# A change to a kernel

A Trainium2 kernel in raw Bass. Each change is traced through the code before it is run; then its result is given, and at the end why.

## The inputs

The reference program's inputs, by name, type and shape:

~~~text
L0_attn_x: float32 [32, 512, 256]
L0_attn_W_in: float32 [1024, 256]
L0_attn_conv_w: float32 [512, 1, 4]
L0_attn_conv_b: float32 [512]
L0_attn_W_x: float32 [129, 512]
L0_attn_A_log: float32 [64]
L0_attn_D: float32 [512]
L0_attn_W_out: float32 [256, 512]
L0_ffn_gate_w: float32 [256, 8]
L0_ffn_gate_b: float32 [8]
L0_ffn_expert_w: float32 [8, 256, 256]
L0_ffn_expert_b: float32 [8, 256]
~~~

## The kernel

This version passes the check below. Parts that the changes do not touch are left out, as marked.

~~~python
from contextlib import ExitStack
import numpy as np
import concourse.bass as bass
from concourse import mybir
P = 128
F32 = mybir.dt.float32
F32R = mybir.dt.float32r
BF16 = mybir.dt.bfloat16
I32 = mybir.dt.int32
U8 = mybir.dt.uint8
ALU = mybir.AluOpType
ACT = mybir.ActivationFunctionType
AX = mybir.AxisListType
EPS = 1e-5
L = 512
DM = 256
DI = 512
DS = 64
DC = 4
E = 8
KB = L // P
QB = 2 * KB
KD = DM // P
CD = DI // P
LEVELS = 7
MAPS = LEVELS + 2
XS_W = DM + 1
NO_TOKEN = 1 << 20
PROJ = 2 * KD + 4 * CD
STAGE_B, STAGE_C = 21, 12
STAGE = STAGE_B + STAGE_C
B_LOGIT, B_BC, B_CT, B_LGT, B_BT, B_EXP, B_RANK = 0, 2, 5, 6, 7, 8, 20
C_TRA, C_XA, C_XB, C_TRB = 21, 25, 27, 29
LEV = 2 * LEVELS
YOUT = 2 * CD + 4
SOFTPLUS = 14
ROUTE = 10
KX = 4
TILE_RING = 8
TURN_AHEAD = 3
UNITS = [(0, 0, 0), (0, 0, 1), (0, 1, 1), (0, 1, 0), (0, 2, 0), (0, 2, 1), (0, 3, 1), (0, 3, 0),
         (1, 0, 0), (1, 0, 1), (1, 1, 1), (1, 1, 0), (1, 2, 0), (1, 2, 1), (1, 3, 0), (1, 3, 1)]
LAG = 2
X_UNIT = [UNITS.index((v // CD, v % CD, 0)) for v in range(2 * CD)]
OF_KIND = [sum(1 for w in UNITS[:u + 1] if w[2] == UNITS[u][2]) for u in range(4 * CD)]
TURNS = 2 * KD
DONE = TURNS + 2 * CD
def shape_constants():
    t = np.arange(P)
    smap = np.zeros((P, MAPS, P), np.float32)
    mask = np.zeros((P, LEVELS, P // 2), np.float32)
    src, dst = t[:, None], t[None, :]
    for l in range(LEVELS):
        h = 1 << l
# ... lines 55 to 63 left out
    code = np.tile(E - np.arange(E, dtype=np.float32), QB)
    reset = np.tile((np.arange(QB) > 0).astype(np.float32), E)
    return smap.reshape(P, -1), mask.reshape(P, -1), ident, upper, code, reset
class Pair:
    def __init__(self, i, off):
        self.i, self.off, self.par = i, off, off % 2
    def plus(self, d):
        return Pair(self.i, self.off + d)
    def count(self, per, k):
        return self.i * (2 * per) + (self.off * per + k)
    def visits(self, per, k=0):
        return self.i * per + (self.off // 2 * per + k)
def after(eng, sem, value):
    if not isinstance(value, int) or value > 0:
        eng.wait_ge(sem, value)
def pass_waits(eng, sem):
    eng.sem_inc(sem, 1)
class Chain:
    def __init__(self, eng, sem, pair, per):
        self.eng, self.sem, self.pair, self.per, self.k = eng, sem, pair, per, 0
    def did(self, ins):
        ins.then_inc(self.sem, 1)
        self.k += 1
    def last(self):
        after(self.eng, self.sem, self.pair.count(self.per, self.k))
def mamba_moe(nc, x, w_in, w_x, w_out, conv, a_row, gate_w, gate_b, ew, eb, smap, mask, ident_d, upper_d,
              rows_d, out):
    T = x.shape[0]
    NPAIR = T // (P * QB)
    CAP = T + P
    DUMMY = E * CAP
    NR = DUMMY + P
    NT = T // P + E
    assert NPAIR % 2 == 0 and NPAIR >= 6 and NT % TILE_RING == 0
    xs_dram = nc.dram_tensor("xs_dram", [NR, XS_W], F32, kind="Internal").ap()
    rs_dram = nc.dram_tensor("rs_dram", [NR, DM], F32, kind="Internal").ap()
    x_pair = x.rearrange("(n q p) d -> n p q d", p=P, q=QB)
    with ExitStack() as ctx:
        def sb(name, shape, dt=F32):
            return ctx.enter_context(nc.sbuf_tensor(name, shape, dt))
        def sb_two(name, shape, other, other_shape):
            at = nc.sbuf_base
            return sb(name, shape), nc.alloc_sbuf_tensor_at(other, other_shape, F32R, offset=at)
        def sem(name):
            return ctx.enter_context(nc.semaphore(name))
        def banks(name):
            return [ctx.enter_context(nc.psum_tensor(f"{name}{i}", [P, 512], F32)) for i in range(2)]
        xn = [sb(f"xn{i}", [P, QB, XS_W]) for i in range(2)]
        stats = sb("stats", [P, QB, 6])
        mv = sb("mv", [P, QB, 2])
# ... lines 114 to 135 left out
        res = sb("res", [P, QB, DM])
# ... lines 137 to 158 left out
        ident = sb("ident", [P, P])
        rows = sb("rows", [P, rows_d.shape[1]])
        upper = sb("upper", [P, P], BF16)
        ones = sb("ones", [P, P], BF16)
# ... lines 163 to 170 left out
        tile_no = rows[:, 152:152 + NT]
        pad_row = rows[:, 152 + NT:160 + NT]
        gm_flat, fac_flat = (v[:, :, :].rearrange("p a n -> p (a n)") for v in (gm, fac))
        w_stage = gm_flat[:, 0:KD * 2 * DI].rearrange("p (k n) -> p k n", k=KD)
        g_stage = gm_flat[:, KD * 2 * DI:KD * (2 * DI + E)].rearrange("p (k n) -> p k n", k=KD)
        wo_stage = gm_flat[:, KD * (2 * DI + E):KD * (2 * DI + E) + CD * DM].rearrange("p (c n) -> p c n", c=CD)
        up_stage, smap_stage = fac_flat[:, 0:P], fac_flat[:, P:P + MAPS * P]
        mask_stage = fac_flat[:, 2 * P + MAPS * P:2 * P + MAPS * P + LEVELS * P // 2]
        small_loaded, win_loaded, large_loaded, win_split, large_ready, pool_consts = map(
            sem, ("small_loaded", "win_loaded", "large_loaded", "win_split", "large_ready", "pool_consts"))
        x_loaded = [sem(f"x_loaded{i}") for i in range(2)]
        xs_sent = [sem(f"xs_sent{i}") for i in range(2)]
        rs_sent = [sem(f"rs_sent{i}") for i in range(2)]
        res_loaded = sem("res_loaded")
        ln_stats, ln_mv, var_ready, rstd_ready, xn_ready = map(
            sem, ("ln_stats", "ln_mv", "var_ready", "rstd_ready", "xn_ready"))
        proj_full, proj_done, hi_ready = map(sem, ("proj_full", "proj_done", "hi_ready"))
        tap_ready, conv_step, z_done, xc_ready = map(sem, ("tap_ready", "conv_step", "z_done", "xc_ready"))
        stage_full, stage_copied = map(sem, ("stage_full", "stage_copied"))
        level_full, level_done, gm_cleared = map(sem, ("level_full", "level_done", "gm_cleared"))
        yout_full, yout_done, gated = map(sem, ("yout_full", "yout_done", "gated"))
        softplus_step, exp_ready, dta_ready, split_ready = map(
            sem, ("softplus_step", "exp_ready", "dta_ready", "split_ready"))
        bdt_ready, bdtc_ready, diag_ready, kq_ready, kx_step = map(
            sem, ("bdt_ready", "bdtc_ready", "diag_ready", "kq_ready", "kx_step"))
        route_step, counted, pos_ready = map(sem, ("route_step", "counted", "pos_ready"))
        free_early = gz[0][:, :, :, :].rearrange("p a b n -> p (a b n)")
        free_late = xc[1][:, :, :, :].rearrange("p a b n -> p (a b n)")
        ew_sb = xc[0][:, :, :, :].rearrange("p a b n -> p (a b n)")
        eb_sb = free_early[:, 0:E * DM]
        tmp = [free_early[:, E * DM + r * NT:E * DM + (r + 1) * NT] for r in range(7)]
        zero = free_early[:, E * DM + 7 * NT:E * DM + 7 * NT + XS_W]
        xs_t = [xn[0][:, r, :] for r in range(TILE_RING)]
        rs_t = [free_late[:, r * DM:(r + 1) * DM] for r in range(TILE_RING)]
        xt_t = [free_late[:, (TILE_RING + r) * DM:(TILE_RING + r + 1) * DM] for r in range(4)]
        prod = yout_bank + level_bank
        turned = proj_bank + stage_bank
        tok_i = [pos[0][:, r:r + 1] for r in range(TILE_RING)]
        signal = sb("signal", [1, 8])
        pad_i = sb("pad_i", [P, E], I32)
        tile_i = sb("tile_i", [1, 3 * NT], I32)
        cnt_i = sb("cnt_i", [P, E], I32)
        table_step, table_ready, pads_ready, pads_sent = map(
            sem, ("table_step", "table_ready", "pads_ready", "pads_sent"))
        ew_loaded = sem("ew_loaded")
        wout_split, y_gated, y_high = map(sem, ("wout_split", "y_gated", "y_high"))
        dve_passed, pool_passed = map(sem, ("dve_passed", "pool_passed"))
        a_exp = sem("a_exp")
        xs_got = [sem(f"xs_got{r}") for r in range(TILE_RING)]
        rs_got = [sem(f"rs_got{r}") for r in range(TILE_RING)]
        out_sent = [sem(f"out_sent{r}") for r in range(TILE_RING)]
        t_turned, t_copied, t_product, t_biased, t_tok, t_sum = map(
            sem, ("t_turned", "t_copied", "t_product", "t_biased", "t_tok", "t_sum"))
        def of_tiles(engine, first, most):
            return nc.values_load_multi_w_load_instructions(tile_i[0:1, bass.ds(first, TILE_RING)], engines=[engine],
                                                            min_val=0, max_val=most)[1]
        def of_tile(engine, at, most):
            return nc.values_load_multi_w_load_instructions(tile_i[0:1, at:at + 1], engines=[engine],
                                                            min_val=0, max_val=most)[1][0]
        block = ctx.enter_context(nc.Block())
        def blk(ap, ab, j):
            return ap[:, :, ab, j * P:(j + 1) * P]
        @block.sync
        def _(sp_eng):
            sp_eng.dma_start(xn[0][:, :, 0:DM], x_pair[0]).then_inc(x_loaded[0], 16)
            small = [(ident[:, :], ident_d), (rows[:, :], rows_d), (a_neg[:, :], a_row), (gb[:, :], gate_b),
                     (convs[:, :, :], conv.rearrange("(c p) n -> p c n", p=P)),
                     (g_stage, gate_w.rearrange("(k p) n -> p k n", p=P))]
            for dst, src in small:
                sp_eng.dma_start(dst, src).then_inc(small_loaded, 16)
            sp_eng.dma_start(w_stage, w_in.rearrange("(k p) n -> p k n", p=P)).then_inc(win_loaded, 16)
            large = [(wx[:, :, :], w_x.rearrange("(c p) n -> p c n", p=P)),
                     (wo_stage, w_out.rearrange("(c p) n -> p c n", p=P)),
                     (up_stage, upper_d), (smap_stage, smap), (mask_stage, mask)]
            for dst, src in large:
                sp_eng.dma_start(dst, src).then_inc(large_loaded, 16)
            sp_eng.dma_start(xn[1][:, :, 0:DM], x_pair[1]).then_inc(x_loaded[1], 16)
            sp_eng.dma_start(res[:, :, :], x_pair[0]).then_inc(res_loaded, 16)
            def pair_loads(n):
                nxt = n.plus(2)
                after(sp_eng, xs_sent[n.par], n.visits(16 * QB, 16 * QB))
                sp_eng.dma_start(xn[n.par][:, :, 0:DM], x_pair[nxt.i * 2 + nxt.off]).then_inc(x_loaded[n.par], 16)
                after(sp_eng, rs_sent[n.par], n.visits(16 * QB, 16 * QB))
                sp_eng.dma_start(res[:, :, :], x_pair[n.i * 2 + n.off + 1]).then_inc(res_loaded, 16)
            with sp_eng.Fori(0, NPAIR // 2 - 1) as i:
                pair_loads(Pair(i, 0))
                pair_loads(Pair(i, 1))
            after(sp_eng, rs_sent[0], 16 * QB * (NPAIR // 2))
            sp_eng.dma_start(res[:, :, :], x_pair[NPAIR - 1]).then_inc(res_loaded, 16)
            sp_eng.wait_ge(yout_done, YOUT * (NPAIR - 1))
            sp_eng.dma_start(ew_sb.rearrange("p (e k n) -> p e k n", e=E, k=KD),
                             ew.rearrange("e (k p) n -> p e k n", p=P)).then_inc(ew_loaded, 16)
            sp_eng.dma_start(eb_sb, eb).then_inc(ew_loaded, 16)
            for par in range(2):
                sp_eng.wait_ge(xs_sent[par], 16 * QB * (NPAIR // 2))
            sp_eng.wait_ge(pads_sent, 32 * (E + 1))
            sp_eng.wait_ge(table_ready, 1)
            def load_xs(row, r):
                sp_eng.dma_start(xs_t[r], xs_dram[bass.ds(row, P), :]).then_inc(xs_got[r], 16)
            def load_rs(row, r):
                sp_eng.dma_start(rs_t[r], rs_dram[bass.ds(row, P), :]).then_inc(rs_got[r], 16)
            row = of_tiles(mybir.EngineType.SP, 0, NR - P)
            for r in range(TILE_RING):
                load_xs(row[r], r)
            for par in range(2):
                sp_eng.wait_ge(rs_sent[par], 16 * QB * (NPAIR // 2))
            for r in range(TILE_RING):
                load_rs(row[r], r)
            with sp_eng.Fori(0, NT // TILE_RING - 1) as i:
                row = of_tiles(mybir.EngineType.SP, i * TILE_RING + TILE_RING, NR - P)
                for r in range(TILE_RING):
                    sp_eng.wait_ge(out_sent[r], i * 16 + 16)
                    load_xs(row[r], r)
                    load_rs(row[r], r)
        @block.tensor
        def _(pe):
            class Use:
                def __init__(self, banks, full, done):
                    self.banks, self.full, self.done = banks, full, done
                def begin(self, pair, per, k):
                    after(pe, self.done, pair.count(per, k - 1))
                    return self.banks[(pair.off * per + k) % 2]
            def proj_begin(m, k):
                at, w = (k - 2, m) if k >= 2 else (k - 2 + PROJ, m.plus(-1))
                u = at - TURNS
                if u >= 0 and UNITS[u][2]:
                    after(pe, z_done, w.count(2 * CD, OF_KIND[u]))
                else:
                    after(pe, proj_done, w.count(DONE, TURNS + OF_KIND[u] if u >= 0 else at + 1))
                return proj_bank[k % 2]
            stage = Use(stage_bank, stage_full, stage_copied)
            level = Use(level_bank, level_full, level_done)
            yout = Use(yout_bank, yout_full, yout_done)
            def turn_x(m, ab, k):
                u = ab * KD + k
# ... lines 306 to 344 left out
            def turn_states(m, u, src):
                ps = stage.begin(m, STAGE, u)
                for j in range(KB):
                    ins = pe.transpose(ps[:, j * P:(j + 1) * P], src[:, 2 * j:2 * j + 2, :], ident[:, :])
                ins.then_inc(stage_full, 1)
# ... lines 350 to 420 left out
            def step(n, do_ab, do_cd):
                m = n.plus(1)
                if do_ab:
                    turn_x(m, 0, 0), turn_x(m, 0, 1)
                if do_cd:
                    for j in range(KB):
                        turn_xc(n, 0, j)
                if do_ab:
                    turn_x(m, 1, 0), turn_x(m, 1, 1)
                for u in range(8):
                    if do_cd and u < LEVELS:
                        score(n, 0, u)
                    if do_ab:
                        project(m, u)
                if do_cd:
                    cross(n, 0), cross(n, 1)
                for u in range(8):
                    if do_ab:
                        project(m, 8 + u)
                    if do_cd and u < LEVELS:
                        score(n, 1, u)
                    if do_cd and u % 2:
                        product_y(n, 0, u // 2)
                if do_cd:
                    for j in range(KB):
                        turn_xc(n, 1, j)
                if do_ab:
                    logits(m, 0), logits(m, 1)
                if do_cd:
                    product_y(n, 1, 0), product_y(n, 1, 1)
                if do_ab:
                    for g in range(3):
                        token_products(m, g)
                if do_cd:
                    product_y(n, 1, 2), product_y(n, 1, 3)
                if do_ab:
                    after(pe, stage_copied, m.count(STAGE, B_BC + 3))
                    turn_states(m, B_CT, bc[:, 1, :, :])
                    turn_logits(m)
                    after(pe, bdt_ready, m.count(1, 1))
                    turn_states(m, B_BT, bdt)
                for e in range(12):
                    if do_ab:
                        exponents(m, e)
                    if do_cd and e % 4 == 3:
                        product_out(n, e // 4)
                if do_ab:
                    rank(m)
                if do_cd:
                    product_out(n, 3)
# ... lines 471 to 481 left out
            def turn_tile(t):
                pe.wait_ge(xs_got[t % TILE_RING], t // TILE_RING * 16 + 16)
                ps, x_t = turned[t % 4], xs_t[t % TILE_RING]
                pe.transpose(ps[:, 0:P], x_t[:, 0:P], ident[:, :])
                pe.transpose(ps[:, P:2 * P], x_t[:, P:2 * P], ident[:, :]).then_inc(t_turned, 1)
            def tile_column(t):
                return of_tile(mybir.EngineType.PE, NT + t, (E - 1) * KD * DM)
            col = [tile_column(t) for t in range(TILE_RING)]
            pe.wait_ge(stage_copied, STAGE * NPAIR)
            for t in range(TURN_AHEAD):
                turn_tile(t)
            for t in range(NT):
                if t + TURN_AHEAD < NT:
                    turn_tile(t + TURN_AHEAD)
                pe.wait_ge(t_copied, t + 1)
                pe.wait_ge(t_sum, t + 1)
                for k in range(KD):
                    ins = pe.matmul(prod[t % 4][:, 0:DM], xt_t[t % 4][:, k * P:(k + 1) * P],
                                    ew_sb[:, bass.ds(col[t % TILE_RING] + k * DM, DM)], start=(k == 0), stop=(k == KD - 1))
                ins.then_inc(t_product, 1)
                if t + TILE_RING < NT:
                    col[t % TILE_RING] = tile_column(t + TILE_RING)
        @block.scalar
        def _(act):
            def staged(pair, k, out_ap, in_ap, fn=ACT.Copy, **kw):
                after(act, stage_full, pair.count(STAGE, k + 1))
                act.activation(out_ap, in_ap, fn, **kw).then_inc(stage_copied, 1)
            def bank(pair, k):
                return stage_bank[(pair.off * STAGE + k) % 2]
            def high_part(m, u):
                after(act, proj_full, m.count(PROJ, u + 1))
                act.activation(xt_hi[:, u % KD, u // KD, :], proj_bank[u % 2][:, :], ACT.Copy).then_inc(hi_ready, 1)
# ... lines 514 to 523 left out
            def silu_x(m, v):
                after(act, proj_done, m.count(DONE, TURNS + OF_KIND[X_UNIT[v]]))
                part = xc[m.par][:, v % CD, v // CD, :]
                act.activation(part, part, ACT.Silu).then_inc(xc_ready, 1)
            def units(m, us):
                for u in us:
                    unit(m, u)
                    for v in range(2 * CD):
                        if X_UNIT[v] == u - LAG:
                            silu_x(m, v)
            def gated_high(n, ab, c):
                after(act, y_gated, n.count(2 * CD, ab * CD + c + 1))
                act.activation(gy_hi[n.par][:, c, ab, :], gz[n.par][:, c, ab, :], ACT.Copy).then_inc(y_high, 1)
# ... lines 537 to 544 left out
            def step(n, do_ab, do_cd):
                m = n.plus(1)
                if do_ab:
                    high_part(m, 0), high_part(m, 1)
                if do_cd:
                    for j in range(KB):
                        staged(n, C_TRA + j, xct[:, j, :], bank(n, C_TRA + j)[:, :])
                if do_ab:
                    high_part(m, 2), high_part(m, 3)
                    units(m, range(8))
                if do_cd:
                    cross_copy(n, 0), cross_copy(n, 1)
                if do_ab:
                    units(m, range(8, 11))
                for c in range(CD):
                    if do_cd and c < CD - 1:
                        gated_high(n, 0, c)
                    if do_ab:
                        units(m, range(11 + 2 * c, min(13 + 2 * c, 16)))
                if do_ab:
                    for v in range(2 * CD):
                        if X_UNIT[v] > 15 - LAG:
                            silu_x(m, v)
                if do_cd:
                    for j in range(KB):
                        staged(n, C_TRB + j, xct[:, j, :], bank(n, C_TRB + j)[:, :])
                if do_ab:
                    w = 2 * DS + 1
                    after(act, bdtc_ready, m.plus(-1).count(1, 1))
                    for ab in range(2):
                        staged(m, B_LOGIT + ab, lgt[:, ab, :], bank(m, B_LOGIT + ab)[0:E, :], ACT.Identity, bias=gb[:, :])
                if do_cd:
                    gated_high(n, 0, CD - 1)
                if do_ab:
                    for g in range(3):
                        nq = min(3, QB - 3 * g)
                        after(act, stage_full, m.count(STAGE, B_BC + g + 1))
                        ps = bank(m, B_BC + g)[:, 0:nq * w].rearrange("p (q n) -> p q n", n=w)
                        for t in range(2):
                            act.activation(bc[:, t, 3 * g:3 * g + nq, :], ps[:, :, t * DS:(t + 1) * DS], ACT.Copy)
                        act.activation(raw_dt[:, 3 * g:3 * g + nq], ps[:, :, 2 * DS], ACT.Copy).then_inc(stage_copied, 1)
                    after(act, softplus_step, m.count(SOFTPLUS, 1))
                    act.activation(sp[1][:, :], sp[0][:, :], ACT.Exp).then_inc(exp_ready, 1)
                if do_cd:
                    gated_high(n, 1, 0), gated_high(n, 1, 1)
                if do_ab:
                    after(act, kx_step, m.plus(-1).count(KX, KX))
                    staged(m, B_CT, ct[:, :], bank(m, B_CT)[:, :])
                    staged(m, B_LGT, lg[:, :, :], bank(m, B_LGT)[:, 0:QB * E].rearrange("p (q e) -> p q e", e=E))
                    staged(m, B_BT, bt[:, :], bank(m, B_BT)[:, :])
                t = MAPS // 3
                for e in range(12):
                    if do_cd and e in (1, 4):
                        gated_high(n, 1, 2 + e // 4)
                    if do_ab:
                        third, j = e // KB, e % KB
                        staged(m, B_EXP + e, fac[:, third * t:(third + 1) * t, j * P:(j + 1) * P],
                               bank(m, B_EXP + e)[:, 0:t * P].rearrange("p (t n) -> p t n", n=P), ACT.Exp)
                if do_ab:
                    staged(m, B_RANK, rk[:, :], bank(m, B_RANK)[:, 0:2 * E])
# ... lines 605 to 615 left out
            step(Pair(0, NPAIR - 1), False, True)
            act.wait_ge(yout_full, YOUT * NPAIR)
            with act.Fori(0, NT // TILE_RING) as i:
                for r in range(TILE_RING):
                    act.wait_ge(t_turned, i * TILE_RING + (r + 1))
                    act.activation(xt_t[r % 4], turned[r % 4][:, 0:DM], ACT.Copy).then_inc(t_copied, 1)
        @block.vector
        def _(dve):
            def ln_stats_of(l):
# ... lines 625 to 628 left out
                after(dve, ln_stats, l.count(1, 1))
                pass_waits(dve, dve_passed)
                for q in range(QB):
                    ins = dve.bn_aggr(mv[:, q, :], stats[:, q, :])
                ins.then_inc(ln_mv, 1)
            def ln_apply(l, first=False):
                after(dve, rstd_ready, l.count(1, 1))
                if first:
# ... lines 637 to 643 left out
            def low_part(m, u):
                after(dve, hi_ready, m.count(2 * KD, u + 1))
                dve.tensor_tensor(xt_lo[:, u % KD, u // KD, :], proj_bank[u % 2][:, :],
                                  xt_hi[:, u % KD, u // KD, :].bitcast(F32), ALU.subtract).then_inc(proj_done, 1)
# ... lines 648 to 657 left out
            def project(m, u):
                ab, c, isz = UNITS[u]
                if not isz:
                    conv(m, u)
# ... lines 662 to 669 left out
            def mask_level(n, ab, l):
# ... lines 671 to 676 left out
                dve.wait_ge(large_ready, 1)
                pass_waits(dve, dve_passed)
                h, g, w = 1 << l, P // 2 >> l, P // 2
                right = gm[:, ab, :].rearrange("p (j g t h) -> p j g t h", j=KB, t=2, h=h)[:, :, 0:g, 1, :]
# ... lines 681 to 684 left out
            def gate_y(n, ab, c):
# ... lines 686 to 691 left out
                dve.scalar_tensor_tensor(y, y, convs[:, c, DC + 1:DC + 2], yout_bank[u % 2][:, :], ALU.mult,
                                         ALU.add).then_inc(yout_done, 1)
                after(dve, yout_done, n.count(YOUT, u + 1))
                dve.tensor_tensor(g, g, y, ALU.mult).then_inc(y_gated, 1)
            def gated_low(n, ab, c):
                after(dve, y_high, n.count(2 * CD, ab * CD + c + 1))
                g = gz[n.par][:, c, ab, :]
                dve.tensor_tensor(gy_lo[n.par][:, c, ab, :], g, gy_hi[n.par][:, c, ab, :].bitcast(F32), ALU.subtract).then_inc(gated, 1)
            def add_residual(n, o):
# ... lines 701 to 704 left out
                dve.tensor_tensor(r, yout_bank[o % 2][:, :].rearrange("p (q d) -> p q d", q=2), r,
                                  ALU.add).then_inc(yout_done, 1)
            raw = raw_dt[:, :]
            def softplus_start(m):
# ... lines 709 to 740 left out
            def route_count(m):
# ... lines 742 to 755 left out
                ch.did(dve.tensor_tensor_scan(cs[:, :, :].rearrange("p e q -> p (e q)"), reset,
                                              oh[:, :, :].rearrange("p e q -> p (e q)"), 0.0, ALU.mult, ALU.add))
                ch.last()
                dve.tensor_copy(rt[:, :], cs[:, :, QB - 1]).then_inc(counted, 1)
                return ch
            def route_place(m, ch):
                after(dve, stage_copied, m.count(STAGE, B_RANK + 1))
                after(dve, pos_ready, m.count(1, 0))
                ch.did(dve.tensor_tensor(b1[:, :], base[:, :], rk[:, 0:E], ALU.add))
                ch.last()
                ch.did(dve.tensor_tensor(cs[:, :, :], cs[:, :, :], b1[:, :].unsqueeze(2).to_broadcast([P, E, QB]), ALU.add))
                ch.last()
                ch.did(dve.tensor_tensor(cs[:, :, :], cs[:, :, :], oh[:, :, :], ALU.mult))
                ch.last()
                ch.did(dve.tensor_reduce(posf[:, :], cs[:, :, :].rearrange("p e q -> p q e"), AX.X, ALU.add))
                assert ch.k == ROUTE
                dve.tensor_tensor(base[:, :], base[:, :], rk[:, E:2 * E], ALU.add)
                ch.last()
                after(dve, xs_sent[m.par], m.visits(16 * QB))
                after(dve, rs_sent[m.par], m.visits(16 * QB))
                dve.tensor_copy(pos[m.par][:, :], posf[:, :]).then_inc(pos_ready, 1)
            def scale_level(m, l):
                h = 1 << l
                after(dve, stage_copied, m.count(STAGE, B_EXP + (l // (MAPS // 3) + 1) * KB))
                f, b, c = (v.rearrange("p (g t h) -> p g t h", t=2, h=h) for v in (fac[:, l, :], bt[:, :], ct[:, :]))
                dve.tensor_tensor(f[:, :, 0, :], f[:, :, 0, :], b[:, :, 0, :], ALU.mult)
                dve.tensor_tensor(f[:, :, 1, :], f[:, :, 1, :], c[:, :, 1, :], ALU.mult).then_inc(kq_ready, 1)
            def scale_between(m):
                suf, pre = fac[:, LEVELS, :], fac[:, LEVELS + 1, :]
# ... lines 785 to 789 left out
                dve.tensor_copy(kx[:, 0:P], pre[:, 2 * P:3 * P])
                dve.tensor_scalar(kx[:, P:2 * P], pre[:, 3 * P:4 * P], tot[:, 1:2], None, ALU.mult)
                dve.tensor_scalar(pre[:, 0:P], suf[:, 0:P], tot[:, 0:1], None, ALU.mult).then_inc(kx_step, 1)
            def sum_diag(m):
                after(dve, bdtc_ready, m.count(1, 1))
                dve.tensor_reduce(diag[:, :], dta[:, :, :], AX.X, ALU.add).then_inc(diag_ready, 1)
            def step(n, do_ab, do_cd, do_ln):
                m, l = n.plus(1), n.plus(2)
                if do_ab:
                    low_part(m, 0), low_part(m, 1)
                if do_cd:
                    clear_gm(n, 0)
                if do_ab:
                    low_part(m, 2), low_part(m, 3)
                for u in range(8):
                    if do_cd and u < LEVELS:
                        mask_level(n, 0, u)
                    if do_ab:
                        project(m, u)
                if do_cd:
                    clear_gm(n, 1)
                for u in range(8):
                    if do_ab:
                        project(m, 8 + u)
                    if do_cd and u < LEVELS:
                        mask_level(n, 1, u)
                    if do_cd and u % 2:
                        gate_y(n, 0, u // 2)
                        if u > 1:
                            gated_low(n, 0, u // 2 - 1)
                if do_ln:
                    ln_stats_of(l)
                if do_cd:
                    gate_y(n, 1, 0), gate_y(n, 1, 1)
                    gated_low(n, 0, 3)
                if do_ab:
                    ch = softplus_start(m)
                    softplus_end(m, ch)
                if do_cd:
                    gate_y(n, 1, 2)
                    gated_low(n, 1, 0), gated_low(n, 1, 1)
                if do_ab:
                    ch = route_count(m)
                if do_cd:
                    gate_y(n, 1, 3)
                    gated_low(n, 1, 2)
                if do_ab:
                    sum_diag(m)
                    for lv in range(3):
                        scale_level(m, lv)
                if do_cd:
                    add_residual(n, 0)
                    gated_low(n, 1, 3)
                if do_ab:
                    for lv in range(3, 6):
                        scale_level(m, lv)
                if do_ln:
                    ln_apply(l, first=do_ln == "first")
                if do_cd:
                    add_residual(n, 1)
                if do_ab:
                    scale_level(m, 6)
                    scale_between(m)
                    route_place(m, ch)
                if do_cd:
                    add_residual(n, 2), add_residual(n, 3)
# ... lines 856 to 864 left out
            dve.wait_ge(a_exp, 1)
            dve.tensor_scalar(a_neg[:, :], a_neg[:, :], -1.0, None, ALU.mult).then_inc(table_step, 1)
            dve.wait_ge(table_step, 3)
            ln_apply(Pair(0, 0), first=True)
            dve.wait_ge(win_split, 1)
            dve.tensor_tensor(win_lo[:, :, :], w_stage, win_hi[:, :, :].bitcast(F32), ALU.subtract).then_inc(win_split, 1)
            step(Pair(0, -1), True, False, "first")
            dve.wait_ge(large_ready, 1)
            dve.tensor_copy(wout_hi[:, :, :], wo_stage).then_inc(wout_split, 1)
            dve.wait_ge(wout_split, 1)
            dve.tensor_tensor(wout_lo[:, :, :], wo_stage, wout_hi[:, :, :].bitcast(F32), ALU.subtract).then_inc(wout_split, 1)
            step(Pair(0, 0), True, True, True)
            with dve.Fori(0, NPAIR // 2 - 2) as i:
                step(Pair(i, 1), True, True, True)
                step(Pair(i, 2), True, True, True)
            step(Pair(0, NPAIR - 3), True, True, True)
            step(Pair(0, NPAIR - 2), True, True, False)
            ch = Chain(dve, table_step, Pair(0, 0), 0)
            ch.k = 3
            ones_row, cnt, ntf, end = tmp[0][:, 0:E], tmp[0][:, E:2 * E], tmp[0][:, 2 * E:3 * E], tmp[0][:, 3 * E:4 * E]
            dve.wait_ge(pos_ready, NPAIR)
            dve.wait_ge(yout_full, YOUT * (NPAIR - 1))
            ch.did(dve.memset(zero[:, 0:DM], 0.0))
            ch.did(dve.memset(zero[:, DM:XS_W], float(NO_TOKEN)))
            ch.did(dve.memset(ones_row, 1.0))
            ch.did(dve.tensor_tensor(cnt, base[:, :], base0, ALU.subtract))
            ch.last()
            dve.tensor_tensor(pad_i[:, :], base[:, :], pad_row, ALU.add).then_inc(pads_ready, 1)
            ch.did(dve.tensor_scalar(cnt_i[:, :], cnt, float(P - 1), None, ALU.add))
            ch.last()
            ch.did(dve.tensor_scalar(cnt_i[:, :], cnt_i[:, :], 7, None, ALU.arith_shift_right))
            ch.last()
            ch.did(dve.tensor_copy(ntf, cnt_i[:, :]))
            ch.last()
            ch.did(dve.tensor_tensor_scan(end, ones_row, ntf, 0.0, ALU.mult, ALU.add))
            ch.last()
            e_j, first, t3 = tmp[1], tmp[2], tmp[3]
            ch.did(dve.memset(e_j, 0.0))
            ch.did(dve.memset(first, 0.0))
            for e in range(E):
                ch.last()
                ch.did(dve.scalar_tensor_tensor(e_j, tile_no, end[:, e:e + 1], e_j, ALU.is_ge, ALU.add))
                ch.did(dve.tensor_scalar(t3, tile_no, end[:, e:e + 1], ntf[:, e:e + 1], ALU.is_ge, ALU.mult))
                ch.last()
                ch.did(dve.tensor_tensor(first, first, t3, ALU.add))
            ch.last()
            ch.did(dve.tensor_tensor(t3, tile_no, first, ALU.subtract))
            ch.did(dve.tensor_scalar(tmp[4], e_j, float(CAP), None, ALU.mult))
            ch.did(dve.tensor_scalar(tmp[5], e_j, float(E - 1), float(KD * DM), ALU.min, ALU.mult))
            ch.did(dve.tensor_scalar(tmp[6], e_j, float(E - 1), float(DM), ALU.min, ALU.mult))
            ch.last()
            ch.did(dve.scalar_tensor_tensor(t3, t3, float(P), tmp[4], ALU.mult, ALU.add))
            ch.last()
            ch.did(dve.tensor_scalar(tile_i[0:1, 0:NT], t3[0:1, :], float(DUMMY), None, ALU.min))
            ch.did(dve.tensor_copy(tile_i[0:1, NT:2 * NT], tmp[5][0:1, :]))
            ch.did(dve.tensor_copy(tile_i[0:1, 2 * NT:3 * NT], tmp[6][0:1, :]))
            ch.last()
            dve.memset(signal[:, 0:1], 0.0).then_inc(table_ready, 1)
            step(Pair(0, NPAIR - 1), False, True, False)
            for b in range(4):
                dve.memset(signal[:, 2 + b:3 + b], 0.0).then_inc(t_sum, 1)
            dve.wait_ge(table_ready, 1)
            def tile_bias(t):
                return of_tile(mybir.EngineType.DVE, 2 * NT + t, (E - 1) * DM)
            col = [tile_bias(t) for t in range(TILE_RING)]
            dve.wait_ge(ew_loaded, 32)
            for t in range(NT):
                r, got = t % TILE_RING, t // TILE_RING * 16 + 16
                dve.wait_ge(xs_got[r], got)
                dve.tensor_copy(tok_i[r], xs_t[r][:, DM:XS_W]).then_inc(t_tok, 1)
                dve.wait_ge(rs_got[r], got)
                dve.tensor_tensor(rs_t[r], rs_t[r], eb_sb[:, bass.ds(col[r], DM)], ALU.add).then_inc(t_biased, 1)
                if t + TILE_RING < NT:
                    col[r] = tile_bias(t + TILE_RING)
                dve.wait_ge(t_biased, t + 1)
                dve.wait_ge(t_product, t + 1)
                dve.tensor_tensor(rs_t[r], prod[t % 4][:, 0:DM], rs_t[r], ALU.add).then_inc(t_sum, 1)
        @block.gpsimd
        def _(pool):
            def rstd_of(l):
                after(pool, ln_mv, l.count(1, 1))
                pass_waits(pool, pool_passed)
                pool.tensor_scalar(var_eps[:, :], mv[:, :, 1], EPS, None, ALU.add).then_inc(var_ready, 1)
                after(pool, var_ready, l.count(1, 1))
                pool.tensor_tensor(rstd[:, :], var_eps[:, :], neg_half[:, :], ALU.pow).then_inc(rstd_ready, 1)
            def state_products(m):
                after(pool, softplus_step, m.count(SOFTPLUS, SOFTPLUS))
                pool.tensor_tensor(bdt[:, :, :], bc[:, 0, :, :], sp[4][:, :].unsqueeze(2).to_broadcast([P, QB, DS]),
                                   ALU.mult).then_inc(bdt_ready, 1)
                after(pool, split_ready, m.count(2, 2))
                after(pool, bdt_ready, m.count(1, 1))
                pool.tensor_tensor(dta[:, :, :], bdt[:, :, :], bc[:, 1, :, :], ALU.mult).then_inc(bdtc_ready, 1)
            def scatter(dst, rows_sb, pair, sent, blocks=range(QB)):
                for q in blocks:
                    pool.indirect_dma_start(dst, bass.IndirectOffsetOnAxis(ap=pos[pair.par][:, q:q + 1], axis=0),
                                            rows_sb[:, q, :], None).then_inc(sent, 16)
            def step(n, do_ab, do_cd, do_ln, before=True):
                m, l = n.plus(1), n.plus(2)
                if before:
                    after(pool, yout_done, n.plus(-1).count(YOUT, YOUT))
                    pass_waits(pool, pool_passed)
                for v in range(2 * CD):
                    if before:
                        scatter(rs_dram[:, :], res, n.plus(-1), rs_sent[1 - n.par], [v])
                if do_ln:
                    rstd_of(l)
                if do_ab:
                    state_products(m)
                    after(pool, pos_ready, m.count(1, 1))
                    pass_waits(pool, pool_passed)
                    scatter(xs_dram[:, :], xn[m.par], m, xs_sent[m.par])
            pool.memset(neg_half[:, :], -0.5).then_inc(pool_consts, 1)
            pool.memset(ones[:, :], 1.0).then_inc(pool_consts, 1)
            pool.wait_ge(pool_consts, 2)
            rstd_of(Pair(0, 0))
            pool.wait_ge(large_loaded, 16 * 5)
            pool.tensor_copy(upper[:, :], up_stage)
            pool.tensor_copy(smap_r[:, :], smap_stage)
            pool.tensor_copy(masks[:, :], mask_stage).then_inc(large_ready, 1)
            step(Pair(0, -1), True, False, True, False)
            step(Pair(0, 0), True, True, True, False)
            with pool.Fori(0, NPAIR // 2 - 2) as i:
                step(Pair(i, 1), True, True, True)
                step(Pair(i, 2), True, True, True)
            step(Pair(0, NPAIR - 3), True, True, True)
            step(Pair(0, NPAIR - 2), True, True, False)
            step(Pair(0, NPAIR - 1), False, True, False)
            pool.wait_ge(pads_ready, 1)
            for dst, w in ((xs_dram, XS_W), (rs_dram, DM)):
                for e in range(E):
                    pool.indirect_dma_start(dst[:, :], bass.IndirectOffsetOnAxis(ap=pad_i[:, e:e + 1], axis=0),
                                            zero[:, 0:w], None).then_inc(pads_sent, 16)
                pool.dma_start(dst[DUMMY:NR, :], zero[:, 0:w]).then_inc(pads_sent, 16)
            for o in range(QB // 2):
                pool.wait_ge(yout_done, YOUT * (NPAIR - 1) + 2 * CD + o + 1)
                scatter(rs_dram[:, :], res, Pair(0, NPAIR - 1), rs_sent[1], [2 * o, 2 * o + 1])
            with pool.Fori(0, NT // TILE_RING) as i:
                for r in range(TILE_RING):
                    pool.wait_ge(t_tok, i * TILE_RING + (r + 1))
                    pool.wait_ge(t_sum, i * TILE_RING + (r + 5))
                    pass_waits(pool, pool_passed)
                    pool.indirect_dma_start(out[:, :], bass.IndirectOffsetOnAxis(ap=tok_i[r], axis=0), rs_t[r], None,
                                            bounds_check=T - 1, oob_is_err=False).then_inc(out_sent[r], 16)
            for r in range(TILE_RING):
                pool.wait_ge(out_sent[r], 16 * (NT // TILE_RING))
def kernel(L0_attn_x, L0_attn_W_in, L0_attn_conv_w, L0_attn_conv_b, L0_attn_W_x, L0_attn_A_log, L0_attn_D, L0_attn_W_out,
           L0_ffn_gate_w, L0_ffn_gate_b, L0_ffn_expert_w, L0_ffn_expert_b):
    import concourse.bacc as bacc
    from concourse.bass_utils import run_bass_kernel_spmd
    x = np.ascontiguousarray(L0_attn_x).reshape(-1, DM)
    T = x.shape[0]
    smap, mask, ident, upper, code, reset = shape_constants()
    p = np.arange(P, dtype=np.float32)[:, None]
    q = np.arange(QB, dtype=np.float32)[None, :]
    e = np.arange(E, dtype=np.float32)[None, :]
    full = lambda v: np.broadcast_to(v, (P, v.shape[-1]))
    rows = np.concatenate([full(code[None]), full(reset[None]), full(e * (T + P) - 1), q * P + p, q * P + p + QB * P,
                           full(np.arange(T // P + E, dtype=np.float32)[None]), full(0 * e) + p + 1], 1).astype(np.float32)
    conv = np.concatenate([np.asarray(L0_attn_conv_w)[:, 0, :], np.asarray(L0_attn_conv_b)[:, None],
                           np.asarray(L0_attn_D)[:, None]], 1)
    arrays = {
        "x": x,
        "w_in": np.asarray(L0_attn_W_in).T,
        "w_x": np.asarray(L0_attn_W_x).T,
        "w_out": np.asarray(L0_attn_W_out).T,
        "conv": conv,
        "a_row": np.broadcast_to(np.asarray(L0_attn_A_log)[None], (P, DS)),
        "gate_w": np.asarray(L0_ffn_gate_w),
        "gate_b": np.asarray(L0_ffn_gate_b)[:, None],
        "ew": np.asarray(L0_ffn_expert_w),
        "eb": np.broadcast_to(np.asarray(L0_ffn_expert_b).reshape(1, -1), (P, E * DM)),
        "smap": smap, "mask": mask, "ident_d": ident, "upper_d": upper, "rows_d": rows,
    }
    nc = bacc.Bacc("TRN2", target_bir_lowering=False, num_devices=1)
    args, feed = {}, {}
    for name, a in arrays.items():
        a = np.ascontiguousarray(a)
        feed[f"in_{name}"] = a
        args[name] = nc.dram_tensor(f"in_{name}", a.shape, mybir.dt.from_np(a.dtype), kind="ExternalInput").ap()
    out = nc.dram_tensor("out_x", [T, DM], F32, kind="ExternalOutput").ap()
    mamba_moe(nc, out=out, **args)
    r = run_bass_kernel_spmd(nc, [feed], core_ids=[0])
    return r.results[0]["out_x"].reshape(L0_attn_x.shape)
~~~

## The check

Each version is built for the chip and then run in the instruction-level simulator with its race detector on. The run must end, and the outputs must be finite and agree with the reference within bounds. A version can fail by a data race, a semaphore race, a deadlock, NaN or inf, wrong values, a read of memory that it has not written, or a refusal by the build. The simulator fills memory that was never written with NaN and refuses most reads of bytes that still belong to an earlier tile. The race detector takes semaphore waits and drains, with what follows from them, as order. Queue order serves between TensorE's matmuls and transposes, except in the row-tile case below; on another engine it does not order a compute instruction's write after an earlier compute instruction's read, whatever the distance. It also counts as data races, when nothing orders them, two engines on one PSUM bank and 32-partition quadrant, reads included; two matmuls from different row tiles of one tiling mode into one bank and quadrant; and two Pool instructions in which different Q7 cores both read or both write the same 16 partitions, the cores being counted from each operand's start partition. A wait on an engine's compute instruction covers its earlier compute instructions. Most reads of SBUF or PSUM bytes last written under another tensor's name are refused, padding included.

## Change 1, to the kernel above

~~~diff
--- before.py
+++ after.py
@@ -96,8 +96,8 @@
     NT = T // P + E
     assert NPAIR % 2 == 0 and NPAIR >= 6 and NT % TILE_RING == 0
     xs_dram = nc.dram_tensor("xs_dram", [NR, XS_W], F32, kind="Internal").ap()
-    rs_dram = nc.dram_tensor("rs_dram", [NR, DM], F32, kind="Internal").ap()
     x_pair = x.rearrange("(n q p) d -> n p q d", p=P, q=QB)
+    out_pair = out[0:T, :].rearrange("(n q p) d -> n p q d", p=P, q=QB)
     with ExitStack() as ctx:
         def sb(name, shape, dt=F32):
             return ctx.enter_context(nc.sbuf_tensor(name, shape, dt))
@@ -180,7 +180,7 @@
             sem, ("small_loaded", "win_loaded", "large_loaded", "win_split", "large_ready", "pool_consts"))
         x_loaded = [sem(f"x_loaded{i}") for i in range(2)]
         xs_sent = [sem(f"xs_sent{i}") for i in range(2)]
-        rs_sent = [sem(f"rs_sent{i}") for i in range(2)]
+        res_sent = sem("res_sent")
         res_loaded = sem("res_loaded")
         ln_stats, ln_mv, var_ready, rstd_ready, xn_ready = map(
             sem, ("ln_stats", "ln_mv", "var_ready", "rstd_ready", "xn_ready"))
@@ -201,7 +201,7 @@
         tmp = [free_early[:, E * DM + r * NT:E * DM + (r + 1) * NT] for r in range(7)]
         zero = free_early[:, E * DM + 7 * NT:E * DM + 7 * NT + XS_W]
         xs_t = [xn[0][:, r, :] for r in range(TILE_RING)]
-        rs_t = [free_late[:, r * DM:(r + 1) * DM] for r in range(TILE_RING)]
+        y_t = [free_late[:, r * DM:(r + 1) * DM] for r in range(TILE_RING)]
         xt_t = [free_late[:, (TILE_RING + r) * DM:(TILE_RING + r + 1) * DM] for r in range(4)]
         prod = yout_bank + level_bank
         turned = proj_bank + stage_bank
@@ -217,10 +217,8 @@
         dve_passed, pool_passed = map(sem, ("dve_passed", "pool_passed"))
         a_exp = sem("a_exp")
         xs_got = [sem(f"xs_got{r}") for r in range(TILE_RING)]
-        rs_got = [sem(f"rs_got{r}") for r in range(TILE_RING)]
         out_sent = [sem(f"out_sent{r}") for r in range(TILE_RING)]
-        t_turned, t_copied, t_product, t_biased, t_tok, t_sum = map(
-            sem, ("t_turned", "t_copied", "t_product", "t_biased", "t_tok", "t_sum"))
+        t_turned, t_copied, t_product, t_tok, t_sum = map(sem, ("t_turned", "t_copied", "t_product", "t_tok", "t_sum"))
         def of_tiles(engine, first, most):
             return nc.values_load_multi_w_load_instructions(tile_i[0:1, bass.ds(first, TILE_RING)], engines=[engine],
                                                             min_val=0, max_val=most)[1]
@@ -250,38 +248,39 @@
                 nxt = n.plus(2)
                 after(sp_eng, xs_sent[n.par], n.visits(16 * QB, 16 * QB))
                 sp_eng.dma_start(xn[n.par][:, :, 0:DM], x_pair[nxt.i * 2 + nxt.off]).then_inc(x_loaded[n.par], 16)
-                after(sp_eng, rs_sent[n.par], n.visits(16 * QB, 16 * QB))
+                after(sp_eng, yout_done, n.count(YOUT, YOUT))
+                sp_eng.dma_start(out_pair[n.i * 2 + n.off], res[:, :, :]).then_inc(res_sent, 16)
+                after(sp_eng, res_sent, n.count(16, 16))
                 sp_eng.dma_start(res[:, :, :], x_pair[n.i * 2 + n.off + 1]).then_inc(res_loaded, 16)
             with sp_eng.Fori(0, NPAIR // 2 - 1) as i:
                 pair_loads(Pair(i, 0))
                 pair_loads(Pair(i, 1))
-            after(sp_eng, rs_sent[0], 16 * QB * (NPAIR // 2))
+            sp_eng.wait_ge(yout_done, YOUT * (NPAIR - 1))
+            sp_eng.dma_start(out_pair[NPAIR - 2], res[:, :, :]).then_inc(res_sent, 16)
+            sp_eng.wait_ge(res_sent, 16 * (NPAIR - 1))
             sp_eng.dma_start(res[:, :, :], x_pair[NPAIR - 1]).then_inc(res_loaded, 16)
-            sp_eng.wait_ge(yout_done, YOUT * (NPAIR - 1))
             sp_eng.dma_start(ew_sb.rearrange("p (e k n) -> p e k n", e=E, k=KD),
                              ew.rearrange("e (k p) n -> p e k n", p=P)).then_inc(ew_loaded, 16)
             sp_eng.dma_start(eb_sb, eb).then_inc(ew_loaded, 16)
             for par in range(2):
                 sp_eng.wait_ge(xs_sent[par], 16 * QB * (NPAIR // 2))
-            sp_eng.wait_ge(pads_sent, 32 * (E + 1))
+            sp_eng.wait_ge(pads_sent, 16 * (E + 1))
             sp_eng.wait_ge(table_ready, 1)
             def load_xs(row, r):
                 sp_eng.dma_start(xs_t[r], xs_dram[bass.ds(row, P), :]).then_inc(xs_got[r], 16)
-            def load_rs(row, r):
-                sp_eng.dma_start(rs_t[r], rs_dram[bass.ds(row, P), :]).then_inc(rs_got[r], 16)
             row = of_tiles(mybir.EngineType.SP, 0, NR - P)
             for r in range(TILE_RING):
                 load_xs(row[r], r)
-            for par in range(2):
-                sp_eng.wait_ge(rs_sent[par], 16 * QB * (NPAIR // 2))
-            for r in range(TILE_RING):
-                load_rs(row[r], r)
+            for o in range(QB // 2):
+                sp_eng.wait_ge(yout_done, YOUT * (NPAIR - 1) + 2 * CD + o + 1)
+                sp_eng.dma_start(out_pair[NPAIR - 1][:, 2 * o:2 * o + 2, :],
+                                 res[:, 2 * o:2 * o + 2, :]).then_inc(res_sent, 16)
             with sp_eng.Fori(0, NT // TILE_RING - 1) as i:
                 row = of_tiles(mybir.EngineType.SP, i * TILE_RING + TILE_RING, NR - P)
                 for r in range(TILE_RING):
-                    sp_eng.wait_ge(out_sent[r], i * 16 + 16)
+                    sp_eng.wait_ge(t_turned, i * TILE_RING + (r + 1))
+                    sp_eng.wait_ge(t_tok, i * TILE_RING + (r + 1))
                     load_xs(row[r], r)
-                    load_rs(row[r], r)
         @block.tensor
         def _(pe):
             class Use:
@@ -772,7 +771,6 @@
                 dve.tensor_tensor(base[:, :], base[:, :], rk[:, E:2 * E], ALU.add)
                 ch.last()
                 after(dve, xs_sent[m.par], m.visits(16 * QB))
-                after(dve, rs_sent[m.par], m.visits(16 * QB))
                 dve.tensor_copy(pos[m.par][:, :], posf[:, :]).then_inc(pos_ready, 1)
             def scale_level(m, l):
                 h = 1 << l
@@ -929,16 +927,15 @@
             col = [tile_bias(t) for t in range(TILE_RING)]
             dve.wait_ge(ew_loaded, 32)
             for t in range(NT):
-                r, got = t % TILE_RING, t // TILE_RING * 16 + 16
-                dve.wait_ge(xs_got[r], got)
+                r, turn = t % TILE_RING, t // TILE_RING
+                dve.wait_ge(xs_got[r], turn * 16 + 16)
+                if turn:
+                    dve.wait_ge(out_sent[r], turn * 16)
                 dve.tensor_copy(tok_i[r], xs_t[r][:, DM:XS_W]).then_inc(t_tok, 1)
-                dve.wait_ge(rs_got[r], got)
-                dve.tensor_tensor(rs_t[r], rs_t[r], eb_sb[:, bass.ds(col[r], DM)], ALU.add).then_inc(t_biased, 1)
+                dve.wait_ge(t_product, t + 1)
+                dve.tensor_tensor(y_t[r], prod[t % 4][:, 0:DM], eb_sb[:, bass.ds(col[r], DM)], ALU.add).then_inc(t_sum, 1)
                 if t + TILE_RING < NT:
                     col[r] = tile_bias(t + TILE_RING)
-                dve.wait_ge(t_biased, t + 1)
-                dve.wait_ge(t_product, t + 1)
-                dve.tensor_tensor(rs_t[r], prod[t % 4][:, 0:DM], rs_t[r], ALU.add).then_inc(t_sum, 1)
         @block.gpsimd
         def _(pool):
             def rstd_of(l):
@@ -954,18 +951,12 @@
                 after(pool, split_ready, m.count(2, 2))
                 after(pool, bdt_ready, m.count(1, 1))
                 pool.tensor_tensor(dta[:, :, :], bdt[:, :, :], bc[:, 1, :, :], ALU.mult).then_inc(bdtc_ready, 1)
-            def scatter(dst, rows_sb, pair, sent, blocks=range(QB)):
-                for q in blocks:
+            def scatter(dst, rows_sb, pair, sent):
+                for q in range(QB):
                     pool.indirect_dma_start(dst, bass.IndirectOffsetOnAxis(ap=pos[pair.par][:, q:q + 1], axis=0),
                                             rows_sb[:, q, :], None).then_inc(sent, 16)
-            def step(n, do_ab, do_cd, do_ln, before=True):
+            def step(n, do_ab, do_ln):
                 m, l = n.plus(1), n.plus(2)
-                if before:
-                    after(pool, yout_done, n.plus(-1).count(YOUT, YOUT))
-                    pass_waits(pool, pool_passed)
-                for v in range(2 * CD):
-                    if before:
-                        scatter(rs_dram[:, :], res, n.plus(-1), rs_sent[1 - n.par], [v])
                 if do_ln:
                     rstd_of(l)
                 if do_ab:
@@ -981,30 +972,26 @@
             pool.tensor_copy(upper[:, :], up_stage)
             pool.tensor_copy(smap_r[:, :], smap_stage)
             pool.tensor_copy(masks[:, :], mask_stage).then_inc(large_ready, 1)
-            step(Pair(0, -1), True, False, True, False)
-            step(Pair(0, 0), True, True, True, False)
+            step(Pair(0, -1), True, True)
+            step(Pair(0, 0), True, True)
             with pool.Fori(0, NPAIR // 2 - 2) as i:
-                step(Pair(i, 1), True, True, True)
-                step(Pair(i, 2), True, True, True)
-            step(Pair(0, NPAIR - 3), True, True, True)
-            step(Pair(0, NPAIR - 2), True, True, False)
-            step(Pair(0, NPAIR - 1), False, True, False)
+                step(Pair(i, 1), True, True)
+                step(Pair(i, 2), True, True)
+            step(Pair(0, NPAIR - 3), True, True)
+            step(Pair(0, NPAIR - 2), True, False)
             pool.wait_ge(pads_ready, 1)
-            for dst, w in ((xs_dram, XS_W), (rs_dram, DM)):
-                for e in range(E):
-                    pool.indirect_dma_start(dst[:, :], bass.IndirectOffsetOnAxis(ap=pad_i[:, e:e + 1], axis=0),
-                                            zero[:, 0:w], None).then_inc(pads_sent, 16)
-                pool.dma_start(dst[DUMMY:NR, :], zero[:, 0:w]).then_inc(pads_sent, 16)
-            for o in range(QB // 2):
-                pool.wait_ge(yout_done, YOUT * (NPAIR - 1) + 2 * CD + o + 1)
-                scatter(rs_dram[:, :], res, Pair(0, NPAIR - 1), rs_sent[1], [2 * o, 2 * o + 1])
+            for e in range(E):
+                pool.indirect_dma_start(xs_dram[:, :], bass.IndirectOffsetOnAxis(ap=pad_i[:, e:e + 1], axis=0),
+                                        zero[:, :], None).then_inc(pads_sent, 16)
+            pool.dma_start(xs_dram[DUMMY:NR, :], zero[:, :]).then_inc(pads_sent, 16)
+            pool.wait_ge(res_sent, 16 * (NPAIR - 1 + QB // 2))
             with pool.Fori(0, NT // TILE_RING) as i:
                 for r in range(TILE_RING):
                     pool.wait_ge(t_tok, i * TILE_RING + (r + 1))
                     pool.wait_ge(t_sum, i * TILE_RING + (r + 5))
                     pass_waits(pool, pool_passed)
-                    pool.indirect_dma_start(out[:, :], bass.IndirectOffsetOnAxis(ap=tok_i[r], axis=0), rs_t[r], None,
-                                            bounds_check=T - 1, oob_is_err=False).then_inc(out_sent[r], 16)
+                    pool.indirect_dma_start(out[:, :], bass.IndirectOffsetOnAxis(ap=tok_i[r], axis=0), y_t[r], None,
+                                            bounds_check=T - 1, oob_is_err=False, compute_op=ALU.add).then_inc(out_sent[r], 16)
             for r in range(TILE_RING):
                 pool.wait_ge(out_sent[r], 16 * (NT // TILE_RING))
 def kernel(L0_attn_x, L0_attn_W_in, L0_attn_conv_w, L0_attn_conv_b, L0_attn_W_x, L0_attn_A_log, L0_attn_D, L0_attn_W_out,
~~~

### Trace

1. The hunks, in order.
   - `rs_dram` goes; `out_pair`, a pair view of `out`, comes.
   - `rs_sent[2]` becomes one `res_sent`.
   - `rs_t` becomes `y_t`, on the same columns of `free_late` (xc[1]).
   - `rs_got` and `t_biased` go.
   - SP `pair_loads` stores `res` to `out_pair` after `yout_done`, then reloads it. The code after the loop does the same for pair NPAIR-2.
   - `pads_sent` is awaited at 16*(E+1). `load_rs` goes, and four partial stores of `res` come. The `xs_t` reload waits on `t_turned` and `t_tok`.
   - DVE `route_place` drops its `rs_sent` wait.
   - The DVE tile loop waits on `out_sent`, then writes `y_t` from `prod` plus `eb_sb`.
   - Pool `scatter` and `step` lose the rs part. Pads go to `xs_dram` only. Pool waits on all of `res_sent`, and the output DMA gets `compute_op=ALU.add`.

2. `out_pair` and layout. T = NPAIR*1024, and `(n q p) d -> n p q d` is the rearrangement `x_pair` uses. `res` is loaded from `x_pair[k]` and stored to `out_pair[k]`. Token ids in `rows` are q*P+p, with +QB*P for the second pair, so a row lands at its token number. The value meant for `out` remains residual + product + bias.

3. SP in the loop. YOUT = 12 (8 gates and 4 residuals). Pair(0,0).count(12,12) = 12, Pair(0,1) gives 24, Pair(1,0) gives 36. DVE issues eight `gate_y(n)` and four `add_residual(n)` before any gate of n+1, so 12(n+1) means that all residuals of pair n are finished. `res_sent` is awaited at 16, 32, 48, with one DMA in flight each time, so no partial increment of a second DMA can fill a count. Only then is `res` reloaded, which orders both the store's read and DVE's writes before the new load.

4. The last trips. With NPAIR = 6 the loop has i = 0, 1 and covers pairs 0..3, bringing `res_sent` to 64. After it comes the wait `yout_done` 60, the store of pair 4, the wait 80, and the load of pair 5. Then four stores at 60+8+o+1 = 69..72 bring `res_sent` to 144. Pool waits for 16*(6-1+4) = 144. The four share the semaphore, but only the full total is awaited. The body of `add_residual` is partly left out; its printed add uses q=2 and the old code scattered blocks 2o, 2o+1 at these same counts, which agrees with the slices stored.

5. Can SP block an engine that it waits for? The x load of n+2 sits behind completion of pair n-1's residuals and `xs_sent` of pair n, which Pool issues in its step n-1. DVE needs the x of n+2 only in `ln_stats_of(l)` at step n, after the residuals of n-1. At the tail SP waits for `pads_sent`, and Pool issues the pads before its wait on `res_sent`. `table_ready` precedes DVE's final step, and the residual load for that step was issued earlier. No cycle.

6. Pads. E indirect DMAs and one plain DMA to `xs_dram` raise `pads_sent` by 16*(E+1), the value SP awaits. `zero[:, :]` is XS_W wide; both of its memsets precede `ch.last()` and `pads_ready`, so each byte is written first.

7. Removed Pool waits: what else did `yout_done` of n-1 protect?
   - `rstd` and `var_eps` for l are rewritten after `ln_mv` of l. DVE raises that in step n, after its `ln_apply(l-1)` in step n-1.
   - `bdt` for m is rewritten after `softplus_step` of m. That follows ACT's copy of `raw_dt`, which follows PE's `token_products(m)`. PE issued the transpose of the previous `bdt` before those, and TensorE queue order serves.
   - `dta` was last read in `sum_diag(m-1)` on DVE, before the softplus of m, and `split_ready` is awaited too.
   - The xs scatter still follows `pos_ready`.
   
   The order therefore does not rest on the removed wait. The hidden parts of the softplus and exponent code are not guessed at.

8. `pos` and `tok_i`. In `route_place` the only remaining reader of `pos[m.par]` is the xs scatter, and `xs_sent[m.par]` at m.visits(128) stays. In the tail `tok_i[r]` is column r of pos[0]. Its first write follows `xs_got[r]`, and SP issued that load after both `xs_sent` totals. Tile 8 rewrites column 0 after `out_sent[0]` >= 16, when the DMA that read it is over.

9. The xs ring. SP reloads slot r for tile t+8 after `t_turned` t+1 and `t_tok` t+1. For tile 0 these are 1 and 1; for r = 7 in trip 0 they are 8 and 8; for tile NT-9 they are NT-8 each. The readers are the two PE transposes (the increment is on the second) and DVE's token copy. Both engines passed their `xs_got[r]` wait before those instructions, so the next +16 cannot outrun a wait.

10. `y_t` at turn 0. xc[1] held pair NPAIR-1. DVE read it in `gate_y`, and its own queue does not order the new write after that read. But the write waits for `t_product` 1, which PE raised after `t_sum` >= 1, and that comes from a `signal` memset behind the whole last step. That path covers DVE's reads, while PE's own reads precede its product. ACT's writes to `xt_t` use the next columns, which are disjoint. With `rs_got` gone no DMA writes these columns.

11. `y_t` later, and PSUM. Tile 8 waits `out_sent[0]` >= 16 before its copy and add. Pool waits for `t_sum` i*8+r+5: four memsets plus tile t, so tile 0 at 5 and tile 9 (i=1, r=1) at 14. PE enters prod[0] for tile 4 at `t_sum` 5, after DVE's read for tile 0. The add has one PSUM and one SBUF input, fp32 to SBUF, which is legal. `eb_sb` is covered by `ew_loaded` 32. Whether PE waits for `ew_loaded` is in lines left out.

12. Does the new tail deadlock? DVE at tile 8 needs `out_sent[0]` = 16; Pool issues that DMA on `t_tok` 1 and `t_sum` 5, plus, with NPAIR = 6, `res_sent` = 144. The last needs DVE's final step, already finished before its tile loop, and SP's stores, issued before SP enters its reload loop. SP's first-ring xs loads precede those stores. PE, looking three tiles ahead, needs xs of tile 8 at t=5, which follows `t_tok` 1 and `t_turned` 1. All reachable.

13. The accumulating DMA. The Trainium skill's DMA page allows accumulate only from GpSimd, which issues it here. The page also warns that repeated indices in one DMA lose addends, and that an accumulate overlapping another access of the same bytes loses data. Each token is in one expert's list once, and pads and dummy tiles carry 1<<20, beyond T-1, so they are dropped. Two tiles in flight touch disjoint rows. Is the base row in place? All plain stores to `out` are complete at `res_sent` = 144 (with NPAIR = 6) before the first accumulate.

14. Would the detector object to two unordered accumulates on `out`? The earlier version had several unordered indirect writes to `out`, with distinct rows by index; an accumulate adds a read of the same rows. By exact rows nothing overlaps. How coarse the detector is for the added read is not shown, nor whether `compute_op` combines with `bounds_check`; both remain as residual risk.

15. Weighing. No printed line yields a wrong count, a cycle, or an uncovered reuse. The riskiest new access is the accumulate's read of `out` rows; `pool.wait_ge(res_sent, 16 * (NPAIR - 1 + QB // 2))` closes it against SP's stores, and unique tokens close it against its siblings. The forecast is that the version will pass.

Verdict before the run: it passes the check (chance of passing: 84 in 100).

### Result

The version passed the check. It also gave the right result on a Trainium2 chip.

## Why change 1 passed

A near version failed with a data race:

~~~text
RaceCondition: Single-core race (core 0)
READ(out_x) without proper synchronization with prior op WRITE(out_x) that updates out_sent4 to 256, but this READ only waited on out_sent4 >= 240. Both are SDMA packets (numbered per (queue, engine) ring, over the whole run, in the order their producers registered them): prior is packet #261 on SWDGE queue 0 (qPoolDynamic) engine 12; current is packet #268 on SWDGE queue 0 (qPoolDynamic) engine 14: different SDMA engines of one queue, and nothing but a waited semaphore orders packets across engines. Remedy: wait the earlier DMA's semaphore before issuing the later one, or keep every packet of [cut]
[cut]
~~~

From that version to this one:

~~~diff
--- before.py
+++ after.py
@@ -26,4 +26,5 @@
 MAPS = LEVELS + 2
 XS_W = DM + 1
+NO_TOKEN = 1 << 20
 PROJ = 2 * KD + 4 * CD
 STAGE_B, STAGE_C = 21, 12
@@ -883,5 +884,5 @@
             dve.wait_ge(yout_full, YOUT * (NPAIR - 1))
             ch.did(dve.memset(zero[:, 0:DM], 0.0))
-            ch.did(dve.tensor_scalar(zero[:, DM:XS_W], pad_row[:, 0:1], float(T - 1), None, ALU.add))
+            ch.did(dve.memset(zero[:, DM:XS_W], float(NO_TOKEN)))
             ch.did(dve.memset(ones_row, 1.0))
             ch.did(dve.tensor_tensor(cnt, base[:, :], base0, ALU.subtract))
@@ -991,5 +992,5 @@
                     pass_waits(pool, pool_passed)
                     pool.indirect_dma_start(out[:, :], bass.IndirectOffsetOnAxis(ap=tok_i[r], axis=0), y_t[r], None,
-                                            compute_op=ALU.add).then_inc(out_sent[r], 16)
+                                            bounds_check=T - 1, oob_is_err=False, compute_op=ALU.add).then_inc(out_sent[r], 16)
             for r in range(TILE_RING):
                 pool.wait_ge(out_sent[r], 16 * (NT // TILE_RING))
@@ -1028,6 +1029,6 @@
         feed[f"in_{name}"] = a
         args[name] = nc.dram_tensor(f"in_{name}", a.shape, mybir.dt.from_np(a.dtype), kind="ExternalInput").ap()
-    out = nc.dram_tensor("out_x", [T + P, DM], F32, kind="ExternalOutput").ap()
+    out = nc.dram_tensor("out_x", [T, DM], F32, kind="ExternalOutput").ap()
     mamba_moe(nc, out=out, **args)
     r = run_bass_kernel_spmd(nc, [feed], core_ids=[0])
-    return r.results[0]["out_x"][:T].reshape(L0_attn_x.shape)
+    return r.results[0]["out_x"].reshape(L0_attn_x.shape)
~~~

The fragile place is the `compute_op=ALU.add` DMA on `out`, which reads rows of `out` as well as writing them, with several tiles in flight. Real tokens are safe: each belongs to one expert, so tiles hit disjoint rows, and `pool.wait_ge(res_sent, 16 * (NPAIR - 1 + QB // 2))` puts every plain residual store first. Pad rows are the exception, because they repeat from tile to tile. Here they carry `float(NO_TOKEN)`, and `bounds_check=T - 1, oob_is_err=False` drops them, so they touch no row.

The near version gave pads the token `pad_row[:, 0:1]` + T - 1, that is p + T, inside an `out` of T + P rows and with no bounds check. Pads of different tiles then accumulate into the same rows. The message names no rows, but it fits this: a READ(out_x) waited for `out_sent4` only to 240, while the WRITE raises it to 256. By slot arithmetic that write is tile 4 + 8*15 = 124; the reader is likely a nearby later tile, both likely on pad rows. The message states the deciding rule: only a waited semaphore orders packets across SDMA engines. The DMA skill page adds that a write landing inside an accumulate's read and write is lost. In the near version those rows were cut off by `[:T]`; no chip run of it is shown.

The trace in hindsight. The forecast was right. Step 13 decided it: unique real tokens, pads at 1<<20 dropped by the bound, and all residual stores complete before the first accumulate. Its 144, like the 64, 80 and 69..72 of step 4, recounts correctly for NPAIR = 6. Step 14 left open whether the detector objects to the added read of distinct rows, and whether `compute_op` combines with `bounds_check`; the pass settles the first for this checker, and the pass and chip run settle the second for this case. Steps 4, 7 and 11 touched left-out lines of `add_residual`, the softplus code and PE, and said so.

To carry over. When a scatter of tiles becomes an accumulating one with several in flight, check the indices of padding and dummy rows as well as the real ones: each must be out of bounds and dropped, or the DMAs that share its row must be ordered, for instance by a waited semaphore.
